# A change to a kernel

A Trainium2 kernel in raw Bass. Each change is traced through the code before it is run; then its result is given, and at the end why.

## The inputs

From the reference program:

~~~python
kernel_name = 'mk_vit_tower_d2_tok_img256_r4_41d4fe'
~~~

The reference program's inputs, by name, type and shape:

~~~text
x: float32 [8, 64, 128, 128]
L0_tok_W_q: float32 [64, 64]
L0_tok_W_k: float32 [64, 64]
L0_tok_W_v: float32 [64, 64]
L0_tok_W_o1: float32 [64, 16]
L0_tok_b_o1: float32 [16]
L0_tok_ln_g: float32 [16]
L0_tok_ln_b: float32 [16]
L0_tok_W_o2: float32 [16, 16]
L0_tok_b_o2: float32 [16]
L0_attn_WQ: float32 [64, 512]
L0_attn_WK: float32 [64, 512]
L0_attn_WV: float32 [64, 512]
L0_attn_Wout: float32 [512, 64]
L0_attn_bout: float32 [64]
L0_ffn_router_w: float32 [8, 64]
L0_ffn_w1: float32 [8, 64, 64]
L0_ffn_b1: float32 [8, 64]
L0_ffn_w2: float32 [8, 64, 64]
L0_ffn_b2: float32 [8, 64]
L1_attn_Wq: float32 [64, 64]
L1_attn_bq: float32 [64]
L1_attn_Wk: float32 [64, 64]
L1_attn_bk: float32 [64]
L1_attn_Wv: float32 [64, 64]
L1_attn_bv: float32 [64]
L1_attn_Wo: float32 [64, 64]
L1_attn_bo: float32 [64]
L1_ffn_ln1_w: float32 [64]
L1_ffn_ln2_w: float32 [64]
L1_ffn_wq: float32 [64, 64]
L1_ffn_wk: float32 [32, 64]
L1_ffn_wv: float32 [32, 64]
L1_ffn_wo: float32 [64, 64]
L1_ffn_router_w: float32 [8, 64]
L1_ffn_w1: float32 [8, 170, 64]
L1_ffn_w2: float32 [8, 64, 170]
L1_ffn_w3: float32 [8, 170, 64]
~~~

## The kernel

This version passes the check below. Parts that the changes do not touch are left out, as marked.

~~~python
from contextlib import ExitStack
import concourse.bass as bass
from concourse import mybir
F32 = mybir.dt.float32
BF16 = mybir.dt.bfloat16
I32 = mybir.dt.int32
U32 = mybir.dt.uint32
ACT = mybir.ActivationFunctionType
ALU = mybir.AluOpType
AX = mybir.AxisListType
P = 128
B = 8
S = 1024
C = 64
T = S // P
NT = B * T
EPS = 1e-5
EPS_RMS = 1e-6
E = 8
HID1 = int(8 / 3 * C)
WD = 128
GRID = 32
OFFSET_SCALE = 4.0
class Scope:
    def __init__(self, nc, ctx, tag):
        self.nc, self.ctx, self.tag = nc, ctx, tag
        self.sems, self.counting, self.held = [], [], ExitStack()
        ctx.push(self.clear)
    def sb(self, name, shape, dt=F32):
        return self.ctx.enter_context(self.nc.sbuf_tensor(f"{self.tag}_{name}", shape, dt))
    def ps(self, name, shape, dt=F32):
        return self.ctx.enter_context(self.nc.psum_tensor(f"{self.tag}_{name}", shape, dt))
    def sem(self, name):
        self.sems.append(self.held.enter_context(self.nc.semaphore(f"{self.tag}_{name}")))
        return self.sems[-1]
# ... lines 36 to 39 left out
                def _(sp):
                    for s in self.sems:
                        sp.sem_clear(s)
        self.held.close()
    def counts(self, names):
        counting = [self.sem(n) for n in names.split()]
        self.counting += counting
        return counting
    def block(self):
        if self.counting:
            with self.nc.Block() as block:
                @block.sync
                def _(sp):
                    for s in self.counting:
                        sp.sem_inc(s, 1)
        return self.ctx.enter_context(self.nc.Block())
def wait(eng, sem, n):
    eng.wait_ge(sem, n + 1)
def need(eng, sem, n):
    if n > 0:
        eng.wait_ge(sem, n)
def split(eng, sem, count, hi, mid, lo, x, rest):
    eng.tensor_copy(hi, x).then_inc(sem, 1)
    eng.wait_ge(sem, count + 1)
    eng.tensor_tensor(rest, x, hi, ALU.subtract).then_inc(sem, 1)
    eng.wait_ge(sem, count + 2)
    eng.tensor_copy(mid, rest).then_inc(sem, 1)
    eng.wait_ge(sem, count + 3)
    eng.tensor_tensor(lo, rest, mid, ALU.subtract).then_inc(sem, 1)
# ... lines 69 to 74 left out
        m.sem(n) for n in ("loaded", "folded", "zeroed", "made_a", "made_w", "made_r", "kept"))
# ... lines 76 to 81 left out
    def _(sp):
        for n, key in enumerate(("q", "k", "v", "o")):
            sp.dma_start(raw[:, n], w[key]).then_inc(loaded, 16)
        if biased:
            for n, key in enumerate(("bq", "bk", "bv")):
                sp.dma_start(bias[:, n:n + 1], w[key]).then_inc(loaded, 16)
    @block.gpsimd
    def _(pool):
        nc.gpsimd.memset(W_aug[:], 0.0).then_inc(zeroed, 1)
        pool.wait_ge(zeroed, 1)
        nc.gpsimd.memset(W_aug[0:1, :, 0, C:C + 1], 1.0).then_inc(zeroed, 1)
        nc.gpsimd.memset(W_aug[C:C + 1, :, 1, C:C + 1], 1.0).then_inc(zeroed, 1)
        pool.wait_ge(zeroed, 3)
# ... lines 95 to 103 left out
        for n, two in ((0, q_two), (2, v_two)):
# ... lines 105 to 139 left out
        ready, loaded = m.sem("ready"), m.sem("loaded")
        step = m.sem("step")
        squared = m.sem("squared")
        rooted = m.sem("rooted")
        block = m.block()
        names = [] if rms else ["sum0", "sum1", "mean0", "mean1", "cen0", "cen1"]
        names += ["ssq0", "ssq1", "rstd0", "rstd1", "out0", "out1"]
        at = {n: k + 1 for k, n in enumerate(names)}
# ... lines 148 to 151 left out
        def _(sp):
            if row is not None:
                src = weight_row if weight_row is not None else bias_row
                sp.dma_start(row[:], src.broadcast_to([P, C])).then_inc(loaded, 16)
# ... lines 156 to 196 left out
        def _(pool):
            nc.gpsimd.memset(eps[:], EPS_RMS if rms else EPS).then_inc(ready, 1)
            if one:
                pool.wait_ge(step, at["out1"])
                nc.gpsimd.memset(out[:, :, 0:1], 1.0).then_inc(ready, 1)
                pool.wait_ge(ready, 2)
def channel_major(nc, tag, ident, V_all, K_all, K_bf):
    with ExitStack() as ctx:
# ... lines 205 to 207 left out
        doubled, turned, kept, cast = (m.sem(n) for n in ("doubled", "turned", "kept", "cast"))
        block = m.block()
        at = lambda b: slice(b * S, (b + 1) * S)
        @block.scalar
        def _(act):
            def double(b):
                need(act, turned, b - 1)
                src = V_all[:, b * T:(b + 1) * T, :].unsqueeze(2).broadcast_to([P, T, 2, C])
# ... lines 216 to 224 left out
        def _(pe):
            for b in range(B):
                need(pe, doubled, b + 1)
                need(pe, kept, b - 1)
                for t in range(T):
                    mm = nc.tensor.transpose(p_t[b % 2][:, t * P:(t + 1) * P],
                                             xt[b % 2][:, t].rearrange("p e c -> p (e c)"), ident[:])
                mm.then_inc(turned, 1)
        @block.vector
        def _(dve):
            for b in range(B):
                need(dve, kept, b + 1)
                nc.vector.tensor_copy(K_bf[:, at(b)], K_all[:, at(b)]).then_inc(cast, 1)
            need(dve, cast, B)
def attention(nc, tag, H, hid, ident, ident_bf, A_all, W_aug, V_all, Q_all, K_all, K_bf, A_row=None, masks=None):
    N = B * H
    HS = S // 2
    causal = masks is not None
    chunks = [(t, e) for t in range(T) for e in range(2) if not causal or e >= t // (T // 2)]
    NC = len(chunks)
    NU = NC // 2
    of_tile = [[c for c, (t, e) in enumerate(chunks) if t == k] for k in range(T)]
    of_unit = [[t for t in range(T) if of_tile[t][-1] // 2 == k] for k in range(NU)]
    RE = 4
# ... lines 249 to 251 left out
    def first_query(c):
        t, e = chunks[c]
        return (t % (T // 2)) * P if causal and e == t // (T // 2) else 0
    def diagonal(c):
        t, e = chunks[c]
        return causal and e == t // (T // 2)
    def keys_seen(t):
        return (t + 1) * P if causal else S
    with ExitStack() as ctx:
# ... lines 261 to 263 left out
        down = m.sb("down", [P, T])
        shift = [m.sb(f"shift{u}", [T, P]) for u in range(2)]
        ex = m.sb("ex", [P, RE, HS])
        z = m.sb("z", [P, HS])
        rden = m.sb("rden", [P, 2, 2, 2])
# ... lines 269 to 272 left out
        p_s = [m.ps(f"p_s{r}", [P, HS]) for r in range(3)]
        p_z = m.ps("p_z", [P, HS])
# ... lines 275 to 294 left out
        block = m.block()
        @block.sync
        def _(sp):
            for i in range(N):
                need(sp, n_kept, i + 1)
                need(sp, q_kept, i + 1)
                for r in range(2):
                    sp.dma_start(q_full[i % 2][r * C:r * C + 1, :], shift[i % 2][:]).then_inc(n_placed, 16)
        @block.tensor
        def _(pe):
# ... lines 305 to 311 left out
            def rows(i, t):
# ... lines 313 to 331 left out
            def turn_shift(i):
                if A_row is None:
                    need(pe, m_taken, T * (i + 1))
                else:
                    need(pe, q_summed, 3 * (i + 1))
                nc.tensor.matmul(p_m[1][0:T, 0:P], down[:], ident[:], start=True, stop=True).then_inc(n_made, 1)
            def score(i, k):
# ... lines 339 to 344 left out
                for r in range(2):
                    c = 2 * k + r
                    t, e = chunks[c]
                    s0 = first_query(c)
                    mm = nc.tensor.matmul(p_s[c % 3][:, s0:HS], K_all[half(r), b * S + t * P:b * S + (t + 1) * P],
                                          q_full[i % 2][half(r), e * HS + s0:(e + 1) * HS], start=True, stop=not diagonal(c))
                for r in range(2):
                    c = 2 * k + r
                    s0 = first_query(c)
# ... lines 354 to 356 left out
            def total(i, t):
# ... lines 358 to 361 left out
                for c in of_tile[t]:
                    e, s0 = chunks[c][1], first_query(c)
# ... lines 364 to 405 left out
        def _(act):
            def cast(i):
                need(act, q_made, i + 1)
                nc.scalar.copy(q_bf[i % 2][:], p_m[0][:]).then_inc(q_cast, 1)
            def keep(i):
                nc.scalar.copy(q_full[i % 2][:], p_m[0][:]).then_inc(q_kept, 1)
            cast(0)
            keep(0)
            for i in range(N):
                for c in range(NC):
                    need(act, s_made, NU * i + c // 2 + 1)
                    need(act, pv_done, NC * i + max(c - RE + 1, 0))
                    s0 = first_query(c)
                    nc.scalar.activation(ex[:, c % RE, s0:HS], p_s[c % 3][:, s0:HS], ACT.Exp).then_inc(exp_done, 1)
# ... lines 420 to 424 left out
        def _(dve):
            def maxima(i, t):
                need(dve, m_made, T * i + t + 1)
                nc.vector.tensor_reduce(down[:, t:t + 1], p_m[(t + 1) % 2][:, 0:keys_seen(t)], AX.X, ALU.max,
                                        negate=True).then_inc(m_taken, 1)
            def constant(i):
                b = i // H
                nc.vector.tensor_tensor(of_row[:], V_all[:, b * T:(b + 1) * T], A_row[:].unsqueeze(1).broadcast_to([P, T, C]),
                                        ALU.mult).then_inc(q_summed, 1)
                need(dve, q_summed, 3 * i + 1)
                nc.vector.tensor_reduce(q_one[:], of_row[:], AX.X, ALU.add).then_inc(q_summed, 1)
            def add_constant(i):
                need(dve, m_taken, T * (i + 1))
                need(dve, q_summed, 3 * i + 2)
                nc.vector.tensor_tensor(down[:], down[:], q_one[:], ALU.add).then_inc(q_summed, 1)
            def keep_shift(i):
                need(dve, n_made, i + 1)
                need(dve, n_placed, 32 * (i - 1))
                nc.vector.tensor_copy(shift[i % 2][:], p_m[1][0:T, 0:P]).then_inc(n_kept, 1)
# ... lines 444 to 451 left out
            def finish(i):
# ... lines 453 to 455 left out
                nc.vector.tensor_copy(z[:], p_z[:]).then_inc(z_kept, 1)
                x = hid[:, b * T:(b + 1) * T, :].rearrange("p (e t) c -> p e t c", e=2)
                for k in range(2):
                    need(dve, y_made, 2 * i + k + 1)
                    p = p_m[1][:, k * HS:k * HS + 4 * (C + 1)].rearrange("p (j e c) -> p e j c", j=2, e=2)
                    nc.vector.reciprocal(rden[:, k], p[:, :, :, C]).then_inc(r_done, 1)
                    need(dve, r_done, 2 * i + k + 1)
                    nc.vector.tensor_tensor(y[:, k], p[:, :, :, 0:C],
                                            rden[:, k].unsqueeze(3).broadcast_to([P, 2, 2, C]),
                                            ALU.mult).then_inc(y_read, 1)
                need(dve, y_read, 2 * i + 2)
                need(dve, h_done, 2 * i)
                for k in range(2):
                    out = x[:, :, 2 * k:2 * k + 2, :]
                    nc.vector.tensor_tensor(out, out, y[:, k], ALU.add).then_inc(h_done, 1)
            queries(0)
            for i in range(N):
                if i + 1 < N:
# ... lines 474 to 480 stand in the diff
        x_p = [m.sb(f"x_p{k}", [P, T, P], BF16) for k in range(2)]
        x_T = [m.sb(f"x_T{k}", [P, S], BF16) for k in range(2)]
        w_raw, w_rest = m.sb("w_raw", [P, P]), m.sb("w_rest", [P, P])
        w_s = m.sb("w_s", [P, 3, P], BF16)
        w_lo = m.sb("w_lo", [P, P], BF16)
# ... lines 486 to 492 stand in the diff
        p_k = m.ps("p_k", [P, S])
        ready, loaded, w_split = m.sem("ready"), m.sem("loaded"), m.sem("w_split")
        (x_split,
         x_turned,
         x_kept,
         projected,
         p_kept,
         v_kept,
         rope_step,
# ... lines 502 to 509 stand in the diff
            for h in range(2):
                sp.dma_start(w_raw[h * C:(h + 1) * C], wqkv).then_inc(loaded, 16)
            sp.dma_start(tab[:], rope).then_inc(loaded, 16)
        @block.gpsimd
        def _(pool):
            nc.gpsimd.memset(q_n[:], 0.0).then_inc(ready, 1)
# ... lines 516 to 529 stand in the diff
                wait(dve, x_turned, b)
                split(nc.vector, x_split, 5 * b + 1, x_p[0][:, :, 0:C], x_p[0][:, :, C:P], x_p[1][:, :, C:P],
                      xn[:, bass.ds(b * T, T), :], rest[:])
                nc.vector.tensor_copy(x_p[1][:, :, 0:C], x_p[0][:, :, 0:C]).then_inc(x_split, 1)
            def by_position(b):
                wait(dve, p_kept, b + 1)
                wait(dve, rope_step, 6 * b)
                of = qkv[:, :, 0:96].rearrange("p t (h d) -> p t h d", d=16)
                cs = lambda k, lo, hi: tab[:, k, :, lo:hi].unsqueeze(2).broadcast_to([P, T, 6, hi - lo])
                tc, ts = (v[:].rearrange("p t (h d) -> p t h d", d=16) for v in (t_cos, t_sin))
                nc.vector.tensor_tensor(tc, of, cs(0, 0, 16), ALU.mult).then_inc(rope_step, 1)
                nc.vector.tensor_tensor(ts[:, :, :, 0:8], of[:, :, :, 8:16], cs(1, 0, 8), ALU.mult).then_inc(rope_step, 1)
# ... lines 542 to 568 stand in the diff
                wait(act, x_turned, b + 1)
                wait(act, projected, b)
                for k in range(2):
                    nc.scalar.copy(x_T[k][:], p_x[k][:]).then_inc(x_kept, 1)
            def keep_projections(b):
                wait(act, projected, b + 1)
                wait(act, rope_step, 6 * b)
# ... lines 576 to 588 stand in the diff
                keep_k(b)
                keep_x(b + 1)
                keep_q(b)
                keep_projections(b + 1)
            keep_k(B - 1)
            keep_q(B - 1)
            wait(act, q_kept, B)
            wait(act, v_kept, B)
        @block.tensor
        def _(pe):
            def turn_x(b):
                wait(pe, x_split, 5 * b + 5)
                wait(pe, x_kept, 2 * b)
                for k in range(2):
                    for t in range(T):
                        mm = nc.tensor.transpose(p_x[k][:, t * P:(t + 1) * P], x_p[k][:, t, :], ident_bf[:])
                mm.then_inc(x_turned, 1)
            def project(b):
                wait(pe, x_kept, 2 * b + 2)
                wait(pe, p_kept, b)
                for t in range(T):
                    for q in range(3):
                        mm = nc.tensor.matmul(p_p[:, t, :], x_T[q // 2][:, t * P:(t + 1) * P], w_s[:, q],
                                              start=(q == 0), stop=(q == 2))
                mm.then_inc(projected, 1)
            def turn_qk(b):
                wait(pe, rope_step, 6 * b + 6)
# ... lines 616 to 625 stand in the diff
                turn_qk(b)
# ... lines 627 to 632 stand in the diff
    with ExitStack() as ctx:
        m = Scope(nc, ctx, tag + "s")
        patch = [m.sb(f"patch{u}", [P, T, 4, C]) for u in range(2)]
        f_ref = m.sb("f_ref", [P, T, 4])
        ref = m.sb("ref", [P, T, 2])
        half = m.sb("half", [P, T, 2, C])
        feat, rest = m.sb("feat", [P, T, C]), m.sb("rest", [P, T, C])
        x_p = [m.sb(f"x_p{k}", [P, T, P], BF16) for k in range(2)]
        x_T = [m.sb(f"x_T{k}", [P, S], BF16) for k in range(2)]
        w_raw, w_rest = m.sb("w_raw", [P, N]), m.sb("w_rest", [P, N])
        w_s, w_lo = m.sb("w_s", [P, 3, N], BF16), m.sb("w_lo", [P, N], BF16)
        o_raw, o_rest, o_sum = m.sb("o_raw", [P, G]), m.sb("o_rest", [P, G]), m.sb("o_sum", [P, 3, G])
        o_p = m.sb("o_p", [P, 3, G], BF16)
        o_s = m.sb("o_s", [P, G], BF16)
        o_rows = m.sb("o_rows", [P, 3])
        rows = m.sb("rows", [P, 4, G])
# ... lines 649 to 661 left out
        ready, loaded, split_w, split_o = (m.sem(n) for n in ("ready", "loaded", "split_w", "split_o"))
        patch_in = [m.sem(f"patch_in{u}") for u in range(2)]
        step = m.sem("step")
# ... lines 665 to 673 left out
        block = m.block()
# ... lines 675 to 679 left out
        at = {n: k + 1 for k, n in enumerate(names)}
        @block.sync
        def _(sp):
# ... lines 683 to 687 left out
            sp.wait_ge(ready, 1)
            for dst, src in loads:
                sp.dma_start(dst, src).then_inc(loaded, 16)
            with sp.Fori(0, B // 2) as g:
                for u in range(2):
                    wait(sp, patch_read[u], g)
                    src = d["patches"][bass.ds((2 * g + u) * S, S), :].rearrange("(t p) c -> p t c", p=P)
                    sp.dma_start(patch[u][:].rearrange("p t k c -> p t (k c)"), src).then_inc(patch_in[u], 16)
        @block.gpsimd
        def _(pool):
            nc.gpsimd.memset(o_raw[:], 0.0).then_inc(ready, 1)
            nc.gpsimd.memset(eps[:], EPS).then_inc(ready, 1)
            nc.gpsimd.memset(h_p[:], 0.0).then_inc(ready, 1)
            nc.gpsimd.iota(base[:], pattern=[[(WD - 1) * WD, B], [0, T], [0, 8]], base=0, channel_multiplier=0,
                           allow_small_or_imprecise_dtypes=True).then_inc(ready, 1)
        @block.vector
        def _(dve):
            dve.wait_ge(ready, 1)
# ... lines 706 to 813 left out
        def _(pe):
# ... lines 815 to 831 left out
            def turn(g, u):
                wait(pe, h_kept[u], g)
                for t in range(T):
                    mm = nc.tensor.transpose(p_h[u][:, t * P:(t + 1) * P],
                                             h_p[:, bass.ds((2 * g + u) * T + t, 1), :].rearrange("p a c -> p (a c)"),
                                             ident_bf[:])
                mm.then_inc(h_turned[u], 1)
# ... lines 839 to 854 left out
def sampled_attention(nc, tag, d, ident, Q_tok, I_all, F_all, hid, fetched, A_all, W_aug, bias_row, fold):
    H = T
    N = B * H
    HS = S // 2
    NC = 2 * T
    R = len(fetched)
    NP = 8
    RE = 4
    LEAD = 12
    AHEAD = 13
    half_of = lambda r: slice(r * C, (r + 1) * C)
    with ExitStack() as ctx:
# ... lines 867 to 870 left out
        K_bf = m.sb("K_bf", [P, 2, S], BF16)
# ... lines 872 to 878 left out
        down = [m.sb(f"down{u}", [P, T]) for u in range(2)]
        shift = [m.sb(f"shift{u}", [T, P]) for u in range(2)]
        ex = m.sb("ex", [P, RE, HS])
        z = m.sb("z", [P, HS])
        rden = m.sb("rden", [P, 2, 2, 2])
# ... lines 884 to 894 left out
        p_q = m.ps("p_q", [P, S])
        p_s = [m.ps(f"p_s{r}", [P, HS]) for r in range(3)]
        p_z = m.ps("p_z", [P, HS])
# ... lines 898 to 923 left out
         ) = (m.sem(n) for n in ("ready", "ln", "squared", "rooted", "doubled", "k_turned", "k_kept", "k_cast"))
# ... lines 925 to 943 left out
        block = m.block()
# ... lines 945 to 1004 left out
            def turn_shift(i):
                need(pe, m_taken, T * (i + 1))
                nc.tensor.matmul(p_q[0:T, HS:HS + P], down[i % 2][:], ident[:], start=True, stop=True).then_inc(n_made, 1)
# ... lines 1008 to 1130 left out
            def raise_scores(u):
                need(act, s_made, u + 1)
                need(act, pv_done, 2 * u - 2)
                for c in (2 * u, 2 * u + 1):
                    nc.scalar.activation(ex[:, c % RE], p_s[c % 3][:], ACT.Exp).then_inc(exp_done, 1)
# ... lines 1136 to 1257 left out
            def maxima(n):
                i, t = divmod(n, T)
                need(dve, m_made, n + 1)
                if t == 0:
                    need(dve, n_made, i - 1)
                reduce(down[i % 2][:, t:t + 1], p_m[:], AX.X, ALU.max, negate=True).then_inc(m_taken, 1)
            def keep_shift(i):
                need(dve, n_made, i + 1)
                need(dve, n_placed, 32 * (i - 1))
                nc.vector.tensor_copy(shift[i % 2][:], p_q[0:T, HS:HS + P]).then_inc(n_kept, 1)
            def keep_totals(i):
                need(dve, pv_done, NC * (i + 1))
                need(dve, y_made, 2 * i)
                nc.vector.tensor_copy(z[:], p_z[:]).then_inc(z_kept, 1)
            def divide(i, r):
                need(dve, y_made, 2 * i + r + 1)
                p = p_q[:, r * HS:r * HS + 4 * (C + 1)].rearrange("p (j e c) -> p e j c", j=2, e=2)
                nc.vector.reciprocal(rden[:, r], p[:, :, :, C]).then_inc(r_done, 1)
                need(dve, r_done, 2 * i + r + 1)
                tt(y[:, r], p[:, :, :, 0:C], rden[:, r].unsqueeze(3).broadcast_to([P, 2, 2, C]),
                   ALU.mult).then_inc(y_read, 1)
# ... lines 1279 to 1393 left out
        w_raw = m.sb("w_raw", [P, E])
        w_rest = m.sb("w_rest", [P, E])
        w_s = m.sb("w_s", [P, 3, E], BF16)
        w_lo = m.sb("w_lo", [P, E], BF16)
        logits, ex, prob, others, eq, named, gate, g_rest = (m.sb(n, [P, NT, E]) for n in (
            "logits", "ex", "prob", "others", "eq", "named", "gate", "g_rest"))
# ... lines 1400 to 1416 left out
        ready, loaded, w_split = m.sem("ready"), m.sem("loaded"), m.sem("w_split")
        step = m.sem("step")
        raised = m.sem("raised")
        joined = m.sem("joined")
        block = m.block()
        @block.sync
        def _(sp):
            for h in range(2):
                sp.dma_start(w_raw[h * C:(h + 1) * C], router).then_inc(loaded, 16)
# ... lines 1426 to 1437 left out
        at = {n: k + 1 for k, n in enumerate(names)}
# ... lines 1439 to 1520 left out
            def turn(g, u):
                wait(pe, x_split, 5 * (2 * g + u) + 5)
                wait(pe, kept[u], 2 * g)
                for k, x in enumerate((x_hm[u], x_hl[u])):
                    for t in range(T):
                        mm = nc.tensor.transpose(p_t[u][:, k, t * P:(t + 1) * P], x[:, t, :], ident_bf[:])
                mm.then_inc(turned[u], 1)
# ... lines 1528 to 1556 left out
def experts(nc, tag, kind, hid, ident, w, X_all, G_all):
    gelu = kind == "gelu"
    hidden = w["w2"].shape[0]
    NK = (hidden + P - 1) // P
# ... lines 1561 to 1568 left out
    with ExitStack() as ctx:
        m = Scope(nc, ctx, tag + "e")
        NW = 1 if gelu else 2
        w_raw = m.sb("w_raw", [P, NK * P])
        w_rest = m.sb("w_rest", [P, NK * P])
        w_lo = m.sb("w_lo", [P, NK * P], BF16)
        w_in = [[m.sb(f"w_in{n}{k}", [P, NK * P], BF16) for k in range(3)] for n in range(NW)]
        w2 = m.sb("w2", [P, NK, C])
        two = m.sb("two", [P, C])
# ... lines 1578 to 1603 left out
        loaded, loaded3, zeroed, w_split, b_split = (m.sem(n) for n in
                                                     ("loaded", "loaded3", "zeroed", "w_split", "b_split"))
        block = m.block()
# ... lines 1607 to 1625 left out
        def _(pool):
            for x in zeroing:
                nc.gpsimd.memset(x[:], 0.0).then_inc(zeroed, 1)
        @block.tensor
        def _(pe):
# ... lines 1631 to 1659 left out
            def turn(n):
                wait(pe, y_kept, n + 1)
                wait(pe, added, n)
                for j in range(J):
                    mm = nc.tensor.matmul(p_o[:, j, :], yT[:, j * P:(j + 1) * P], two[:], start=True, stop=True)
                mm.then_inc(turned, 1)
# ... lines 1666 to 1726 left out
            def add(n):
                wait(dve, turned, n + 1)
                x = hid[:, bass.ds(n * J, J), :]
                nc.vector.tensor_tensor(x, x, p_o[:], ALU.add).then_inc(added, 1)
# ... lines 1731 to 1752 left out
def build(nc, ins, out, stages):
    with ExitStack() as ctx:
        g = Scope(nc, ctx, "g")
        hid = g.sb("hid", [P, NT, C])
        ident = g.sb("ident", [P, P])
        ident_bf = g.sb("ident_bf", [P, P], BF16)
# ... lines 1759 to 1761 left out
        with nc.Block() as block:
            @block.gpsimd
            def _(pool):
                nc.gpsimd.memset(ident[:], 0.0).then_inc(made, 1)
# ... lines 1766 to 1769 left out
                nc.gpsimd.tensor_copy(ident_bf[:], ident[:]).then_inc(made, 1)
                pool.wait_ge(made, 3)
            @block.sync
            def _(sp):
                if "h" in ins:
                    sp.dma_start(hid[:], ins["h"].rearrange("(t p) c -> p t c", p=P)).then_inc(loaded, 16)
                    sp.wait_ge(loaded, 16)
# ... lines 1777 to 1784 left out
        def attn_layer(k):
            tag, H, _, _, bias_row = layers[k]
            A_all, W_aug, A_row = made[k]
# ... lines 1788 to 1792 left out
            with ExitStack() as sub:
                m = Scope(nc, sub, tag)
                V_all = m.sb("V_all", [P, NT, C])
                K_all = m.sb("K_all", [P, B * S])
                K_bf = m.sb("K_bf", [P, B * S], BF16)
# ... lines 1798 to 1808 left out
        if folded:
            with ExitStack() as sub:
                m = Scope(nc, sub, "tk")
                Q_all = m.sb("Q_all", [P, NT, C])
# ... lines 1813 to 1817 left out
        def moe_layer(tag, kinds, hid, router, norm_row, w):
            with ExitStack() as sub:
# ... lines 1820 to 1822 left out
                with ExitStack() as inner:
                    xn = Scope(nc, inner, tag + "i").sb("xn", [P, NT, C])
                    normalise(nc, tag + "v", hid, xn, rms=kinds[0] == "rms", weight_row=norm_row)
                    gates(nc, tag, kinds[0], hid, xn, ident_bf, router, X_all, G_all)
                experts(nc, tag, kinds[1], hid, ident, w, X_all, G_all)
# ... lines 1828 to 1831 left out
        if "attn1" in stages:
            attn_layer(1)
        xs = g.sb("xs", [P, NT, C])
        last = "moe1" in stages or "gqa" in stages
        if last:
            normalise(nc, "n1", hid, xs)
# ... lines 1838 to 1886 stand in the diff
        with nc.Block() as block:
            @block.sync
            def _(sp):
                if last:
                    sp.wait_ge(summed, 1)
                sp.dma_start(out.rearrange("(t p) c -> p t c", p=P), hid[:] if not last or "attn0" in stages else xs[:]).then_inc(stored, 16)
                sp.wait_ge(stored, 16)
            @block.vector
            def _(dve):
                if last:
                    nc.vector.tensor_tensor(hid[:], hid[:], xs[:], ALU.add).then_inc(summed, 1)
def host_layout(v, np):
    ins = {}
    if "x" in v:
# ... lines 1901 to 1903 left out
        at = (line + np.float32(1)) * np.float32(0.5) * np.float32(WD - 1)
# ... lines 1905 to 1918 left out
        ins["o_rows"] = (np.array([0, 0, 0, 1, 1, 2, 3, 3]).repeat(16)[:, None] == np.arange(3)).astype(np.float32)
# ... lines 1920 to 1924 left out
    for n in "qkv":
        ins[f"W{n}1"] = v[f"L1_attn_W{n}"].reshape(C, 1, C)
        ins[f"b{n}1"] = v[f"L1_attn_b{n}"].reshape(C, 1)
    ins["Wo1T"] = v["L1_attn_Wo"].T.reshape(C, 1, C)
    ins["bo1"] = v["L1_attn_bo"].reshape(1, C)
    of_expert = lambda n: (np.arange(E)[:, None] == np.arange(E * n)[None, :] // n).astype(np.float32)
    ins["router0"] = v["L0_ffn_router_w"].T
    ins["w1_0"] = v["L0_ffn_w1"].transpose(1, 0, 2).reshape(C, E * C)
    ins["w2_0"] = v["L0_ffn_w2"].reshape(E * C, C)
# ... lines 1934 to 1944 stand in the diff
                     np.sin(np.concatenate([angle, angle], -1)) * np.repeat(np.float32([-1, 1]), 8)])
    ins["rope"] = rope.astype(np.float32).reshape(2, T, P, 16).transpose(2, 0, 1, 3)
    ins["wqkv"] = np.concatenate([v["L1_ffn_wq"], v["L1_ffn_wk"], v["L1_ffn_wv"]]).T
    ins["woT"] = v["L1_ffn_wo"].T
    ins["ln1"] = v["L1_ffn_ln1_w"].reshape(1, C)
    ins["router1"] = v["L1_ffn_router_w"].T
# ... lines 1951 to 1956 left out
def kernel(**inputs):
    import numpy as np
# ... lines 1959 to 1961 left out
    ins = host_layout(v, np)
# ... lines 1963 to 1966 left out
    for name, a in ins.items():
        arrays[name] = np.ascontiguousarray(a)
        aps[name] = nc.dram_tensor(name, arrays[name].shape, mybir.dt.from_np(arrays[name].dtype),
                                   kind="ExternalInput").ap()
# ... lines 1971 to 1975 left out
~~~

## The check

Each version is built for the chip and then run in the instruction-level simulator with its race detector on. The run must end, and the outputs must be finite and agree with the reference within bounds. A version can fail by a data race, a semaphore race, a deadlock, NaN or inf, wrong values, a read of memory that it has not written, or a refusal by the build. The simulator fills memory that was never written with NaN and refuses most reads of bytes that still belong to an earlier tile. The race detector takes semaphore waits and drains, with what follows from them, as order. Queue order serves between TensorE's matmuls and transposes, except in the row-tile case below; on another engine it does not order a compute instruction's write after an earlier compute instruction's read, whatever the distance. It also counts as data races, when nothing orders them, two engines on one PSUM bank and 32-partition quadrant, reads included; two matmuls from different row tiles of one tiling mode into one bank and quadrant; and two Pool instructions in which different Q7 cores both read or both write the same 16 partitions, the cores being counted from each operand's start partition. A wait on an engine's compute instruction covers its earlier compute instructions. Most reads of SBUF or PSUM bytes last written under another tensor's name are refused, padding included.

## Change 1, to the kernel above

~~~diff
--- before.py
+++ after.py
@@ -474,7 +474,7 @@
                     queries(i + 1)
                 finish(i)
             need(dve, h_done, 2 * N)
-def rotary_heads(nc, tag, xn, ident, ident_bf, wqkv, rope, V_all, Q_all, K_all, K_bf):
+def rotary_heads(nc, tag, xn, ident, ident_bf, wqkv, rope, V_all, Q_all, Q_bf, K_all, K_bf):
     with ExitStack() as ctx:
         m = Scope(nc, ctx, tag + "r")
         rest = m.sb("rest", [P, T, C])
@@ -486,7 +486,7 @@
         tab = m.sb("tab", [P, 2, T, 16])
         qkv = m.sb("qkv", [P, T, P])
         t_cos, t_sin = m.sb("t_cos", [P, T, 96]), m.sb("t_sin", [P, T, 96])
-        q_n, k_n = m.sb("q_n", [P, T, P]), m.sb("k_n", [P, T, P])
+        q_n, k_n = m.sb("q_n", [P, T, 4, 32]), m.sb("k_n", [P, T, 4, 32])
         p_x = [m.ps(f"p_x{k}", [P, S], BF16) for k in range(2)]
         p_p = m.ps("p_p", [P, T, P])
         p_q = m.ps("p_q", [P, S])
@@ -502,8 +502,8 @@
          qk_turned,
          q_kept,
          k_kept,
-         k_cast,
-         ) = m.counts("x_split x_turned x_kept projected p_kept v_kept rope_step qk_turned q_kept k_kept k_cast")
+         cast,
+         ) = m.counts("x_split x_turned x_kept projected p_kept v_kept rope_step qk_turned q_kept k_kept cast")
         block = m.block()
         @block.sync
         def _(sp):
@@ -516,14 +516,15 @@
             nc.gpsimd.memset(k_n[:], 0.0).then_inc(ready, 1)
             nc.gpsimd.memset(V_all[:], 0.0).then_inc(ready, 1)
             pool.wait_ge(ready, 3)
-            for e in range(2):
-                nc.gpsimd.memset(k_n[:, :, e * C:e * C + 1], 1.0).then_inc(ready, 1)
-            nc.gpsimd.memset(V_all[:, :, 0:1], 1.0).then_inc(ready, 1)
+            nc.gpsimd.memset(k_n[:, :, :, 0:1], 1.0).then_inc(ready, 1)
+            nc.gpsimd.memset(V_all[:, :, :, 0:1], 1.0).then_inc(ready, 1)
         @block.vector
         def _(dve):
             dve.wait_ge(loaded, 48)
-            split(nc.vector, w_split, 0, w_s[:, 0], w_s[:, 1], w_lo[:], w_raw[:], w_rest[:])
-            dve.wait_ge(w_split, 4)
+            nc.vector.tensor_scalar(w_raw[:, 0:C], w_raw[:, 0:C], 0.25, None, ALU.mult).then_inc(w_split, 1)
+            dve.wait_ge(w_split, 1)
+            split(nc.vector, w_split, 1, w_s[:, 0], w_s[:, 1], w_lo[:], w_raw[:], w_rest[:])
+            dve.wait_ge(w_split, 5)
             nc.vector.tensor_copy(w_s[0:C, 2], w_lo[0:C]).then_inc(w_split, 1)
             nc.vector.tensor_copy(w_s[C:P, 2], w_s[C:P, 0]).then_inc(w_split, 1)
             def split_x(b):
@@ -542,27 +543,27 @@
                 nc.vector.tensor_tensor(ts[:, :, :, 8:16], of[:, :, :, 0:8], cs(1, 8, 16), ALU.mult).then_inc(rope_step, 1)
                 wait(dve, rope_step, 6 * b + 3)
                 wait(dve, qk_turned, b)
-                both = lambda v: v[:, :, 0:C].unsqueeze(2).broadcast_to([P, T, 2, C])
-                nc.vector.tensor_tensor(q_n[:].rearrange("p t (e c) -> p t e c", e=2), both(t_cos), both(t_sin),
-                                        ALU.add).then_inc(rope_step, 1)
+                four = lambda v: v[:, :, 0:C].rearrange("p t (h d) -> p t h d", h=4)
+                nc.vector.tensor_tensor(q_n[:, :, :, 1:17], four(t_cos), four(t_sin), ALU.add).then_inc(rope_step, 1)
                 two = lambda v: v[:, :, C:96].rearrange("p t (g d) -> p t g d", g=2)
                 for e in range(2):
-                    nc.vector.tensor_tensor(
-                        k_n[:, :, e * C:(e + 1) * C].rearrange("p t (g d) -> p t g d", g=2)[:, :, :, 1:17],
-                        two(t_cos), two(t_sin), ALU.add).then_inc(rope_step, 1)
+                    nc.vector.tensor_tensor(k_n[:, :, e:4:2, 1:17], two(t_cos), two(t_sin),
+                                            ALU.add).then_inc(rope_step, 1)
             def parts(b):
                 wait(dve, k_kept, b + 1)
                 at = bass.ds(b * S, S)
-                nc.vector.tensor_copy(K_bf[:, at], K_all[:, at]).then_inc(k_cast, 1)
+                nc.vector.tensor_copy(K_bf[:, at], K_all[:, at]).then_inc(cast, 1)
+                wait(dve, q_kept, b + 1)
+                nc.vector.tensor_copy(Q_bf[:, at], Q_all[:, at]).then_inc(cast, 1)
             split_x(0)
-            dve.wait_ge(ready, 6)
+            dve.wait_ge(ready, 5)
             with dve.Fori(0, B - 1) as b:
                 by_position(b)
                 split_x(b + 1)
                 parts(b)
             by_position(B - 1)
             parts(B - 1)
-            wait(dve, k_cast, B)
+            wait(dve, cast, 2 * B)
         @block.scalar
         def _(act):
             def keep_x(b):
@@ -576,13 +577,14 @@
                 wait(act, v_kept, b)
                 nc.scalar.copy(qkv[:], p_p[:]).then_inc(p_kept, 1)
                 wait(act, p_kept, b + 1)
-                nc.scalar.copy(V_all[:, bass.ds(b * T, T), 1:33], qkv[:, :, 96:P]).then_inc(v_kept, 1)
+                nc.scalar.copy(V_all[:, bass.ds(b * T, T), :, 1:17],
+                               qkv[:, :, 96:P].rearrange("p t (g d) -> p t g d", g=2)).then_inc(v_kept, 1)
             def keep_k(b):
                 wait(act, qk_turned, b + 1)
                 nc.scalar.copy(K_all[:, bass.ds(b * S, S)], p_k[:]).then_inc(k_kept, 1)
             def keep_q(b):
                 nc.scalar.copy(Q_all[:, bass.ds(b * S, S)], p_q[:]).then_inc(q_kept, 1)
-            act.wait_ge(ready, 6)
+            act.wait_ge(ready, 5)
             keep_x(0)
             keep_projections(0)
             with act.Fori(0, B - 1) as b:
@@ -616,10 +618,10 @@
                 wait(pe, q_kept, b)
                 wait(pe, k_kept, b)
                 for t in range(T):
-                    nc.tensor.transpose(p_k[:, t * P:(t + 1) * P], k_n[:, t, :], ident[:])
-                    mm = nc.tensor.transpose(p_q[:, t * P:(t + 1) * P], q_n[:, t, :], ident[:])
+                    nc.tensor.transpose(p_k[:, t * P:(t + 1) * P], k_n[:, t].rearrange("p h d -> p (h d)"), ident[:])
+                    mm = nc.tensor.transpose(p_q[:, t * P:(t + 1) * P], q_n[:, t].rearrange("p h d -> p (h d)"), ident[:])
                 mm.then_inc(qk_turned, 1)
-            pe.wait_ge(w_split, 6)
+            pe.wait_ge(w_split, 7)
             turn_x(0)
             project(0)
             with pe.Fori(0, B - 1) as b:
@@ -627,6 +629,248 @@
                 turn_x(b + 1)
                 project(b + 1)
             turn_qk(B - 1)
+def grouped_attention(nc, tag, xs, ident, ident_bf, w_o, V_all, Q_all, Q_bf, K_all, K_bf, masks):
+    NH, HD, G = 4, 16, 32
+    HS = S // 2
+    units = [(t, e) for e in range(2) for t in range(T) if e >= t // (T // 2)]
+    NU = len(units)
+    rows_of = [(t, e) for t in range(T) for e in range(t // (T // 2) + 1)]
+    AHEAD = NU + 3
+    NR = 3
+    grp = lambda h: slice(h * G, (h + 1) * G)
+    def first_query(t, e):
+        return (t % (T // 2)) * P if e == t // (T // 2) else 0
+    def diagonal(t, e):
+        return e == t // (T // 2)
+    def keys_seen(t, e):
+        return min((t + 1) * P - e * HS, HS)
+    with ExitStack() as ctx:
+        m = Scope(nc, ctx, tag + "a")
+        down = [m.sb(f"down{u}", [P, NH, T]) for u in range(2)]
+        later = m.sb("later", [P, NH, T // 2])
+        shift = [m.sb(f"shift{u}", [NH * T, P]) for u in range(2)]
+        ex = m.sb("ex", [P, 2, NH, HS])
+        z = m.sb("z", [P, 2, HS])
+        rden = m.sb("rden", [P, T // 2, NH])
+        y = m.sb("y", [P, T // 2, NH, HD])
+        y_T = m.sb("y_T", [NH * HD, HS])
+        p_s = m.ps("p_s", [P, NH, HS])
+        p_r = [m.ps(f"p_r{r}", [P, HS]) for r in range(NR)]
+        p_z = m.ps("p_z", [P, HS])
+        (s_made,
+         exp_done,
+         pv_done,
+         z_kept,
+         r_made,
+         r_taken,
+         joined,
+         n_placed,
+         inverted,
+         ) = (m.sem(n) for n in ("s_made", "exp_done", "pv_done", "z_kept", "r_made", "r_taken", "joined", "n_placed",
+                                 "inverted"))
+        block = m.block()
+        use = {}
+        def number(*key):
+            use[key] = len(use)
+        def number_step(n):
+            b, u = divmod(n, NU)
+            if n + AHEAD < B * NU:
+                for h in range(NH):
+                    number("rows", n + AHEAD, h)
+            if n >= 0:
+                for k, kind in enumerate(("z", "y", "out")):
+                    if u == 1 + k and b > 0:
+                        number(kind, b - 1, 1)
+                    if u == 5 + k:
+                        number(kind, b, 0)
+            if u == 9 and b + 1 < B:
+                number("shift", b + 1)
+        for n in range(-AHEAD, B * NU):
+            number_step(n)
+        for kind in ("z", "y", "out"):
+            number(kind, B - 1, 1)
+        @block.sync
+        def _(sp):
+            for b in range(B):
+                need(sp, r_taken, use["shift", b] + 1)
+                for h in range(NH):
+                    sp.dma_start(Q_all[h * G:h * G + 1, b * S:(b + 1) * S], shift[b % 2][h * T:(h + 1) * T, :]).then_inc(n_placed, 16)
+        @block.tensor
+        def _(pe):
+            def bank(*key):
+                need(pe, r_taken, use[key] - NR + 1)
+                return p_r[use[key] % NR]
+            def rows(n, h):
+                b, k = divmod(n, NU)
+                t, e = rows_of[k]
+                w = keys_seen(t, e)
+                out = bank("rows", n, h)
+                mm = nc.tensor.matmul(out[:, 0:w], Q_bf[grp(h), b * S + t * P:b * S + (t + 1) * P],
+                                      K_bf[grp(h), b * S + e * HS:b * S + e * HS + w], start=True, stop=not diagonal(t, e))
+                if diagonal(t, e):
+                    mm = nc.tensor.matmul(out[:, w - P:w], ident_bf[:], masks[0], start=False, stop=True)
+                mm.then_inc(r_made, 1)
+            def turn_shift(b):
+                out = bank("shift", b)
+                need(pe, joined, b + 1)
+                nc.tensor.matmul(out[0:NH * T, 0:P], down[b % 2][:].rearrange("p h t -> p (h t)"), ident[:],
+                                 start=True, stop=True).then_inc(r_made, 1)
+            def turn_z(b, e):
+                out = bank("z", b, e)
+                need(pe, z_kept, 2 * b + e + 1)
+                for j in range(T // 2):
+                    mm = nc.tensor.transpose(out[:, j * P:(j + 1) * P], z[:, e, j * P:(j + 1) * P], ident[:])
+                mm.then_inc(r_made, 1)
+            def turn_y(b, e):
+                out = bank("y", b, e)
+                need(pe, r_taken, use["z", b, e] + 1)
+                for j in range(T // 2):
+                    mm = nc.tensor.transpose(out[0:NH * HD, j * P:(j + 1) * P], y[:, j].rearrange("p h d -> p (h d)"), ident[:])
+                mm.then_inc(r_made, 1)
+            def project_out(b, e):
+                out = bank("out", b, e)
+                need(pe, r_taken, use["y", b, e] + 1)
+                for j in range(T // 2):
+                    mm = nc.tensor.matmul(out[:, j * C:(j + 1) * C], y_T[:, j * P:(j + 1) * P], w_o[:], start=True, stop=True)
+                mm.then_inc(r_made, 1)
+            def score(n):
+                b, u = divmod(n, NU)
+                t, e = units[u]
+                s0 = first_query(t, e)
+                if u == 0:
+                    need(pe, n_placed, 64 * (b + 1))
+                for h in range(NH):
+                    if h % 2 == 0:
+                        need(pe, exp_done, 2 * n - 1 + h // 2)
+                    mm = nc.tensor.matmul(p_s[:, h, s0:HS], K_all[grp(h), b * S + t * P:b * S + (t + 1) * P],
+                                          Q_all[grp(h), b * S + e * HS + s0:b * S + (e + 1) * HS],
+                                          start=True, stop=not diagonal(t, e))
+                    if h % 2 == 1 and not diagonal(t, e):
+                        mm.then_inc(s_made, 1)
+                if diagonal(t, e):
+                    for h in range(NH):
+                        mm = nc.tensor.matmul(p_s[:, h, s0:s0 + P], ident_bf[:], masks[1], start=False, stop=True)
+                        if h % 2 == 1:
+                            mm.then_inc(s_made, 1)
+            def total(n):
+                b, u = divmod(n, NU)
+                t, e = units[u]
+                s0 = first_query(t, e)
+                need(pe, exp_done, 2 * n + 2)
+                if t == 0:
+                    need(pe, z_kept, 2 * b + e)
+                for h in range(NH):
+                    nc.tensor.matmul(p_z[grp(h), s0:HS], V_all[:, b * T + t, h // 2, :], ex[:, n % 2, h, s0:HS],
+                                     start=(t == 0), stop=(t == max(k for k, f in units if f == e))).then_inc(pv_done, 1)
+            def step(n):
+                b, u = divmod(n, NU)
+                if n + 1 < B * NU:
+                    score(n + 1)
+                ahead = n + AHEAD < B * NU
+                for h in range(2):
+                    if ahead:
+                        rows(n + AHEAD, h)
+                total(n)
+                for h in range(2, NH):
+                    if ahead:
+                        rows(n + AHEAD, h)
+                for k, turn in enumerate((turn_z, turn_y, project_out)):
+                    if u == 1 + k and b > 0:
+                        turn(b - 1, 1)
+                    if u == 5 + k:
+                        turn(b, 0)
+                if u == 9 and b + 1 < B:
+                    turn_shift(b + 1)
+            for n in range(-AHEAD, 0):
+                for h in range(NH):
+                    rows(n + AHEAD, h)
+                if n % NU == 9:
+                    turn_shift(n // NU + 1)
+            score(0)
+            for n in range(B * NU):
+                step(n)
+            turn_z(B - 1, 1)
+            turn_y(B - 1, 1)
+            project_out(B - 1, 1)
+        @block.scalar
+        def _(act):
+            def raise_scores(n):
+                t, e = units[n % NU]
+                s0 = first_query(t, e)
+                need(act, pv_done, NH * (n - 1))
+                for k in range(2):
+                    need(act, s_made, 2 * n + k + 1)
+                    nc.scalar.activation(ex[:, n % 2, 2 * k:2 * k + 2, s0:HS], p_s[:, 2 * k:2 * k + 2, s0:HS],
+                                         ACT.Exp).then_inc(exp_done, 1)
+            def keep_totals(b, e):
+                need(act, pv_done, NH * (b * NU + (T // 2 if e == 0 else NU)))
+                if b > 0:
+                    need(act, r_made, use["z", b - 1, e] + 1)
+                nc.scalar.copy(z[:, e], p_z[:]).then_inc(z_kept, 1)
+            raise_scores(0)
+            for n in range(B * NU):
+                if n + 1 < B * NU:
+                    raise_scores(n + 1)
+                if n % NU == T // 2 - 1:
+                    keep_totals(n // NU, 0)
+                if n % NU == NU - 1:
+                    keep_totals(n // NU, 1)
+        @block.vector
+        def _(dve):
+            tt, reduce = nc.vector.tensor_tensor, nc.vector.tensor_reduce
+            def bank(*key):
+                need(dve, r_made, use[key] + 1)
+                return p_r[use[key] % NR]
+            def maxima(n, h):
+                b, k = divmod(n, NU)
+                t, e = rows_of[k]
+                if k == 0 and h == 0 and b >= 2:
+                    need(dve, r_made, use["shift", b - 2] + 1)
+                src = bank("rows", n, h)
+                dst = down[b % 2][:, h, t:t + 1] if e == 0 else later[:, h, t - T // 2:t - T // 2 + 1]
+                reduce(dst, src[:, 0:keys_seen(t, e)], AX.X, ALU.max, negate=True).then_inc(r_taken, 1)
+            def join(b):
+                need(dve, r_taken, use["rows", (b + 1) * NU - 1, NH - 1] + 1)
+                late = down[b % 2][:, :, T // 2:T]
+                tt(late, late, later[:], ALU.min).then_inc(joined, 1)
+            def keep_shift(b):
+                src = bank("shift", b)
+                need(dve, n_placed, 64 * (b - 1))
+                nc.vector.tensor_copy(shift[b % 2][:], src[0:NH * T, 0:P]).then_inc(r_taken, 1)
+            def divide(b, e):
+                src = bank("z", b, e)[:].rearrange("p (j h c) -> p j h c", h=NH, c=G)
+                nc.vector.reciprocal(rden[:], src[:, :, :, 0]).then_inc(inverted, 1)
+                need(dve, inverted, 2 * b + e + 1)
+                tt(y[:], src[:, :, :, 1:HD + 1], rden[:].unsqueeze(3).broadcast_to([P, T // 2, NH, HD]),
+                   ALU.mult).then_inc(r_taken, 1)
+            def keep_y(b, e):
+                src = bank("y", b, e)
+                nc.vector.tensor_copy(y_T[:], src[0:NH * HD, :]).then_inc(r_taken, 1)
+            def add(b, e):
+                src = bank("out", b, e)
+                x = xs[:, b * T + e * (T // 2):b * T + (e + 1) * (T // 2), :]
+                tt(x, x, src[:, 0:(T // 2) * C].rearrange("p (j c) -> p j c", c=C), ALU.add).then_inc(r_taken, 1)
+            def step(n):
+                b, u = divmod(n, NU)
+                if n + AHEAD < B * NU:
+                    for h in range(NH):
+                        maxima(n + AHEAD, h)
+                if n >= 0:
+                    for k, take in enumerate((divide, keep_y, add)):
+                        if u == 1 + k and b > 0:
+                            take(b - 1, 1)
+                        if u == 5 + k:
+                            take(b, 0)
+                if u == 8 and b + 1 < B:
+                    join(b + 1)
+                if u == 9 and b + 1 < B:
+                    keep_shift(b + 1)
+            for n in range(-AHEAD, B * NU):
+                step(n)
+            divide(B - 1, 1)
+            keep_y(B - 1, 1)
+            add(B - 1, 1)
+            need(dve, r_taken, len(use))
 def sampling_points(nc, tag, d, ident_bf, Q_all, I_all, F_all):
     G = 16
     N = C + G
@@ -1838,49 +2082,37 @@
         if "gqa" in stages:
             with ExitStack() as sub:
                 m = Scope(nc, sub, "q1")
-                A_all = m.sb("A_all", [P, 4, 2, C])
-                W_aug = m.sb("W_aug", [P, 4, 2, C + 1])
-                V_all = m.sb("V_all", [P, NT, C])
+                V_all = m.sb("V_all", [P, NT, 2, 32])
                 Q_all = m.sb("Q_all", [P, B * S])
+                Q_bf = m.sb("Q_bf", [P, B * S], BF16)
                 K_all = m.sb("K_all", [P, B * S])
                 K_bf = m.sb("K_bf", [P, B * S], BF16)
                 masks = m.sb("masks", [P, 2, P], BF16)
                 masks_32 = m.sb("masks_32", [P, 2, P])
+                w_o = m.sb("w_o", [C, C])
                 w_loaded, w_ready = m.sem("w_loaded"), m.sem("w_ready")
                 with nc.Block() as block:
                     @block.gpsimd
                     def _(pool):
-                        nc.gpsimd.memset(W_aug[:], 0.0).then_inc(w_ready, 1)
                         nc.gpsimd.memset(masks_32[:], 0.0).then_inc(w_ready, 1)
-                        pool.wait_ge(w_ready, 2)
+                        pool.wait_ge(w_ready, 1)
                         for k, sign in enumerate((1, -1)):
                             nc.gpsimd.affine_select(out=masks_32[:, k], in_=masks_32[:, k], compare_op=ALU.is_ge,
                                                     fill=-1e30, base=0, pattern=[[-sign, P]],
                                                     channel_multiplier=sign).then_inc(w_ready, 1)
+                        pool.wait_ge(w_ready, 3)
+                        nc.gpsimd.tensor_copy(masks[:], masks_32[:]).then_inc(w_ready, 1)
                         pool.wait_ge(w_ready, 4)
-                        nc.gpsimd.tensor_copy(masks[:], masks_32[:]).then_inc(w_ready, 1)
-                        pool.wait_ge(w_ready, 5)
-                        nc.gpsimd.memset(W_aug[0:1, :, 0, C:C + 1], 1.0).then_inc(w_ready, 1)
-                        pool.wait_ge(w_ready, 6)
-                        nc.gpsimd.memset(W_aug[C:C + 1, :, 1, C:C + 1], 1.0).then_inc(w_ready, 1)
-                        pool.wait_ge(w_ready, 7)
                     @block.sync
                     def _(sp):
-                        for r in range(2):
-                            for e in range(2):
-                                sp.dma_start(A_all[r * C:(r + 1) * C, :, e], ins["pick"]).then_inc(w_loaded, 16)
-                        sp.wait_ge(w_ready, 7)
-                        for h in range(4):
-                            for e in range(2):
-                                o = e * C + 1 + 16 * (h // 2)
-                                sp.dma_start(W_aug[o:o + 16, h, e, 0:C], ins["woT"][h * 16:(h + 1) * 16]).then_inc(w_loaded, 16)
-                        sp.wait_ge(w_loaded, 16 * 12)
+                        sp.dma_start(w_o[:], ins["woT"]).then_inc(w_loaded, 16)
+                        sp.wait_ge(w_loaded, 16)
                 with ExitStack() as inner:
                     xn = Scope(nc, inner, "q1i").sb("xn", [P, NT, C])
                     normalise(nc, "q1v", xs, xn, rms=True, weight_row=ins["ln1"])
-                    rotary_heads(nc, "q1", xn, ident, ident_bf, ins["wqkv"], ins["rope"], V_all, Q_all, K_all, K_bf)
-                attention(nc, "q1", 4, xs, ident, ident_bf, A_all, W_aug, V_all, Q_all, K_all, K_bf,
-                          masks=(masks[:, 0], masks[:, 1]))
+                    rotary_heads(nc, "q1", xn, ident, ident_bf, ins["wqkv"], ins["rope"], V_all, Q_all, Q_bf, K_all, K_bf)
+                grouped_attention(nc, "q1", xs, ident, ident_bf, w_o, V_all, Q_all, Q_bf, K_all, K_bf,
+                                  (masks[:, 0], masks[:, 1]))
         if "moe1" in stages:
             moe_layer("m1", ("rms", "silu"), xs, ins["router1"], ins["ln2"],
                       {"w1": ins["w1_1"], "w3": ins["w3_1"], "w2": ins["w2_1"], "spread": ins["spread1"]})
@@ -1934,11 +2166,6 @@
     ins["b1_0"] = v["L0_ffn_b1"].reshape(E * C // P, P).T
     ins["b2_0"] = v["L0_ffn_b2"]
     ins["spread0"] = of_expert(C)
-    pick = np.zeros((C, 4, C), np.float32)
-    for h in range(4):
-        for d in range(16):
-            pick[16 * h + d, h, 1 + 32 * (h // 2) + d] = 0.25
-    ins["pick"] = pick
     freq = 1.0 / 10000.0 ** (np.arange(0, 16, 2, dtype=np.float32) / 16)
     angle = np.outer(np.arange(S, dtype=np.float32), freq)
     rope = np.stack([np.cos(np.concatenate([angle, angle], -1)),
~~~

### Trace

**1. The hunks in order.**
- `rotary_heads` gains `Q_bf`. `q_n` and `k_n` become `[P, T, 4, 32]`. `k_cast` becomes `cast`.
- The Pool block makes 5 `ready` increments. The query weights get a 0.25 scale. `w_split` now ends at 7.
- `by_position` and `parts` write four slots of 32 and cast both K and Q. `V_all` is written as `[.., 2, 32]`. The transposes read `k_n[:, t]` and `q_n[:, t]` as (h d).
- `grouped_attention` is new. It has `down`, `later`, `shift`, `ex`, `z`, `rden`, `y`, `y_T`; PSUM `p_s` (4 banks), `p_r` (3) and `p_z` (1); nine semaphores; and a static numbering `use` of the uses of `p_r`.
- In `build`, `A_all` and `W_aug` go, `Q_bf` and `w_o` come, and `w_ready` ends at 4. The host drops `pick`.

**2. Rotary counts.** Pool makes three memsets, waits for 3, then makes two more, so `ready` is 5. DVE and ACT both wait for 5. `w_split`: `tensor_scalar` makes 1 and `dve.wait_ge(w_split, 1)` follows. `split(..., 1, ...)` makes 2, 3, 4 and 5 with waits at 2, 3 and 4. The wait at 5 follows, then two copies make 7, and PE waits for 7. `loaded` is 48 from three DMAs. `cast` gets two per batch, and the last wait is for 2·8. All of these agree.

**3. Rotary data.** `k_n[:, :, e:4:2, 1:17]` takes slots 0,2 for e=0 and 1,3 for e=1, with g=0,1. Slot h therefore holds group h//2, and both sides are `[P, T, 2, 16]`. Slot column 0 is 1 in K and 0 in Q. Columns 17 to 31 stay zero from the memsets. `parts` waits for `k_kept` and `q_kept` of b before its casts. ACT's `keep_q(b)` needs nothing from DVE that lies behind `parts(b)`, since `split_x(b + 1)` is issued before it. No cycle forms.

**4. Build block.** `w_ready` runs: memset 1, two selects 2 and 3, wait 3, copy 4, wait 4. `w_o` is one DMA, waited at 16. The masks are p−j≥0 for rows of queries and j−p≥0 for rows of keys, which suits `masks[0]` in `rows` and `masks[1]` in `score`.

**5. Space.** PSUM is 4+3+1 = 8 banks, which fits. In SBUF, `Q_bf` adds 16 KiB per partition and about 4 KiB goes with `A_all` and `W_aug`. The global scope is partly left out, so the total cannot be formed.

**6. Scores and row tiles.** `score` reads `K_all[grp(h)]`, K=32, and writes bank h of `p_s`. Two row tiles never share a `p_s` bank. `rows` rotates `p_r`, and `need(pe, r_taken, use[key] - NR + 1)` makes DVE finish the bank's earlier use first. Different row tiles meet a bank only across that wait. The mask matmul follows its own head's matmul on all 128 rows, a different tiling mode. `total` uses K=128 and column tiles 0, 32, 64 and 96 of `p_z`. The Trainium skill's PSUM page puts the zero region at bank × quadrant, so each head's `start=(t == 0)` clears only its own quadrant. At t=0, s0 is 0 for both e, so all 512 columns are opened.

**7. `n_placed`.** PE waits 64(b+1) at `score(b*NU)`. The next batch's shift DMAs need `turn_shift(b+1)`, issued at u=9 of batch b, after that wait. So increments of two batches do not mix. `keep_shift(b)` waits 64(b−1), which is complete by the same chain, and that protects `shift[b % 2]`.

**8. The step numbering by hand.** `units`: e=0 gives t=0..3 and e=1 gives t=0..7, so NU=12. `rows_of` is 4·1+4·2=12. AHEAD=15. The prologue runs n=−15..−1.
- n=−4: divmod(−4, 12) is (−1, 8). DVE runs `join(0)`, after rows 11 are taken. Correct.
- n=−3: (−1, 9). PE runs `turn_shift(0)`, waiting for `joined` 1. Correct.
- n=−15: divmod(−15, 12) is (−2, 9), and u is 9 here too. Is the shift branch guarded against b+1 = −1? The only guard is `b + 1 < B`, and −1 < 8 holds. `number("shift", -1)` is entered as use 4.

**9. What the engines do at n=−15.** PE runs `rows(0, h)` for the four heads (uses 0 to 3), then `if n % NU == 9:` holds, since −15 % 12 is 9. The call is `turn_shift(n // NU + 1)` = `turn_shift(-1)`. `bank("shift", -1)` finds use 4 and waits for `r_taken` ≥ 2. `need(pe, joined, 0)` emits no wait, as `need` asks n > 0. The matmul then reads `down[-1 % 2]`, that is all 32 columns of `down[1]`.

**10. Who has written `down[1]` by then?** The writers are `maxima` and `join`. `maxima(m, h)` writes `down[b % 2]` with b = m//12, so `down[1]` is first touched for m=12, in DVE's step n=−3. `join(1)` comes at n=8. No memset covers `down`. Could DVE run ahead to n=−3 before PE's matmul? DVE's own step(−15) runs `keep_shift(-1)`, where `need(dve, r_made, use[key] + 1)` waits for `r_made` ≥ 5, and the fifth increment is this very matmul's. So on every schedule the matmul precedes the first write of `down[1]`. This also excludes a race on those bytes.

**11. What the bytes hold.** `down` is allocated after the `inner` scope with `xn` and the rotary tensors is released. The bytes either belong to one of those earlier tensors, whose reads are refused, or were never written and hold NaN. The result only goes to `shift[1]`; `sp` loops b from 0, so it is never placed into `Q_all`. The output would not change, but the read itself is the fault.

**12. Remaining places.** `exp_done` waits: `2 * n - 1` for h=0 and `2 * n` for h=2, matching two activations per step. `z`: `src` viewed as (j h c) = 4·4·32 = 512, column 0 the total, 1:17 the values. `y` transposed is 64 rows, and `w_o` is `[64, 64]`. PE and DVE walk `p_r` in the order of `number_step`, the extra use 4 included, so no deadlock appears.

**13. Weighing.** The fault of step 10 is certain on every schedule and falls at the very start of `grouped_attention`. Nothing found in the rotary part comes before it. The forecast is a refused read of `down[1]` in the spurious `turn_shift(-1)`. An SBUF overflow at build is a lesser, unformed risk.

Verdict before the run: it reads memory that it has not written, or goes out of bounds (chance of passing: 4 in 100).

### Result

The version read memory that it had not written, or went out of bounds.

~~~text
RuntimeError: Attempt to read data for sbuf tensor q1a_down1 (id: 227) accessed memory that's potentially conflicting with
  - q1i_xn (line 30, 
~~~

## Trying a fix

Steps 8 to 11 of the trace found this fault: `q1a_down1` is the `down[1]` that `turn_shift(-1)` reads at n=−15, and `q1i_xn` is the released `xn` whose bytes it holds; the message is cut there. A repair by guards must exclude batch −1 from the numbering, PE and DVE together.

~~~diff
--- before.py
+++ after.py
@@ -684,5 +684,5 @@
                     if u == 5 + k:
                         number(kind, b, 0)
-            if u == 9 and b + 1 < B:
+            if u == 9 and 0 <= b + 1 < B:
                 number("shift", b + 1)
         for n in range(-AHEAD, B * NU):
@@ -785,5 +785,5 @@
                 for h in range(NH):
                     rows(n + AHEAD, h)
-                if n % NU == 9:
+                if n >= -NU and n % NU == 9:
                     turn_shift(n // NU + 1)
             score(0)
@@ -864,5 +864,5 @@
                 if u == 8 and b + 1 < B:
                     join(b + 1)
-                if u == 9 and b + 1 < B:
+                if u == 9 and 0 <= b + 1 < B:
                     keep_shift(b + 1)
             for n in range(-AHEAD, B * NU):
~~~

The three guards drop the same use, so `r_made`, `r_taken` and `len(use)` still agree; the shift of batch 0 stays at n=−3. `join` needs no guard, since u=8 occurs in the prologue only at n=−4. The first read of `down[1]` then follows `join(1)`. Bank turns move by one for later uses, but every wait follows `use`. The risk left is a later fault in `grouped_attention`, such as a race or an error bound, that the early stop hid. Chance of passing: 84 in 100.

The patched version passed the check.

The pass confirms that the three guards together remove the refused read and leave the waits, counts and values right in the simulator; the patched version was not run on a chip. The patch cures the fault: a turn with no batch is gone, and no overlap or part of the change is lost. One correction: "The first read of `down[1]` then follows `join(1)`" is false, as `join(1)` itself reads columns 4 to 7 of each head, after `maxima` wrote them.

## Why change 1 failed

The deciding rule is the check's: most reads of SBUF or PSUM bytes last written under another tensor's name are refused, this matmul's read of `down[1]` among them. It applies even where the value read is never used.

Before the change there was no `grouped_attention`, so neither its numbering nor its prologue over negative steps existed.

By the code a chip's result would be unharmed: the value lands only in `shift[1]`, which `keep_shift(1)` overwrites before `sp` places it for b = 1 (not run on a chip).

The trace in hindsight. Steps 8 to 10 decided it: the phantom `("shift", -1)` at n = -15, the vanished `joined` wait, and the proof that DVE cannot write `down[1]` first. Recounted, use 4, `r_taken` ≥ 2, `r_made` ≥ 5 and rows 12 at n = -3 all hold.

Step 11 left open whether the bytes were an earlier tensor's or never written; the message settles it as `q1i_xn`. Step 5 could form no SBUF total because of left-out lines; a version was built and ran, so space was not the fault. The trace named no second fault. The pass of the patched version supports steps 2 to 7 and 12 in the simulator only, and step 12 only without the extra use 4, which the patched version does not have.

To carry over. When a software pipeline's prologue runs over negative step numbers, evaluate `divmod` and `%` at every negative step for every guarded action. Where a step would act on a batch below zero, the guard must exclude it, since here a wait count of zero or less emits no wait; where no step does, as with `join` here, no lower bound is needed.
